# A change to a kernel

A Trainium2 kernel in raw Bass. Each change is traced through the code before it is run; then its result is given, and at the end why.

## The inputs

The reference program's inputs, by name, type and shape:

~~~text
L0_attn_x: float32 [1, 2048, 128]
L0_attn_Wq: float32 [128, 128]
L0_attn_Wk: float32 [128, 128]
L0_attn_Wv: float32 [128, 128]
L0_attn_Wo: float32 [128, 128]
L0_attn_gamma: float32 [128]
L0_attn_beta: float32 [128]
L0_ffn_ln1_w: float32 [128]
L0_ffn_ln2_w: float32 [128]
L0_ffn_Wq: float32 [128, 128]
L0_ffn_bq: float32 [128]
L0_ffn_Wk: float32 [128, 32]
L0_ffn_bk: float32 [32]
L0_ffn_Wv: float32 [128, 32]
L0_ffn_bv: float32 [32]
L0_ffn_qn_w: float32 [8]
L0_ffn_kn_w: float32 [8]
L0_ffn_Wg: float32 [8, 8]
L0_ffn_bg: float32 [8]
L0_ffn_Wo: float32 [128, 128]
L0_ffn_bo: float32 [128]
L0_ffn_Wr: float32 [128, 8]
L0_ffn_br: float32 [8]
L0_ffn_W1: float32 [8, 128, 512]
L0_ffn_b1: float32 [8, 512]
L0_ffn_W2: float32 [8, 256, 128]
L0_ffn_b2: float32 [8, 128]
~~~

## The kernel

This version passes the check below. Parts that the changes do not touch are left out, as marked.

~~~python
import numpy as np
from contextlib import ExitStack
import concourse.bass as bass
from concourse import mybir
F32 = mybir.dt.float32
BF16 = mybir.dt.bfloat16
I32 = mybir.dt.int32
U32 = mybir.dt.uint32
ALU = mybir.AluOpType
ACT = mybir.ActivationFunctionType
AX = mybir.AxisListType.X
P = 128
S = 2048
T = S // P
NH, HD = 16, 8
NKV = 4
HG = 4
NA = NH // HG
NG = 2 * NA
CH = 512
NC = S // CH
BPC = CH // P
NE, HID = 8, 256
SCALE = float(HD) ** -0.5
PARTS = 3
STACK = PARTS * PARTS * HD
# ... lines 27 to 32 left out
NT = S // P + NE - 1
ROW = P + 1
YRING = 4
LAG = 2
# ... lines 37 to 44 stand in the diff
    d = BPC * c
    full = [(c, [(kb, 0, 0)]) for kb in range(d + 1)]
    return full + [(c, [(d + 1, P, 0), (d + 3, 3 * P, 3 * P)]), (c, [(d + 2, 2 * P, 0)])]
# ... lines 48 to 94 left out
ROUTED = n + 11
FFN_AT[ROUTED + 2] = [("N", 0)]
FFN_AT[ROUTED + 4] = [("B", 0)]
SCATTER = ROUTED + 5
EXPERTS = SCATTER + 3
# ... lines 100 to 146 left out
for k in range((NT + BPC - 1) // BPC):
    MOE_AT.setdefault(MOE0 - 3 + 4 * k, []).append(("E", k))
for j in range(NT + 2):
# ... lines 150 to 159 left out
def bank_uses():
# ... lines 161 to 165 left out
    for n in range(END):
# ... lines 167 to 178 left out
        for name, k in works(n):
            if name == "M":
                if k < NT:
                    out.append((("up", k), 4, "D"))
# ... lines 183 to 194 left out
READ = {r: {key: i for i, key in enumerate([k for k, b, x in USES if x == r])} for r in ("A", "D")}
def before_use():
    out, last = {}, {}
    for key, bank, reader in USES:
        out[key] = last.get(bank)
        last[bank] = key
    return out
BEFORE_USE = before_use()
F_W, F_B, F_COS, F_SIN, F_COL, F_QK = 0, 192, 384, 448, 512, 520
NF = 536
# ... lines 205 to 213 stand in the diff
        def sem(name):
            return ctx.enter_context(nc.semaphore(name))
        XN = sb("XN", [P, T, P])
        QA = sb("QA", [P, NBUF, NC, HG, CH], BF16)
# ... lines 218 to 223 left out
        AOA = sb("AOA", [P, T, P])
        FC = sb("FC", [P, 4, CH])
# ... lines 226 to 228 left out
        CON = sb("CON", [P, NK])
# ... lines 230 to 240 left out
        HS = sb("HS", [P, 3, BPC * 20])
        SHB = sb("SHB", [1, 2, P], BF16)
        MP = sb("MP", [P, HG * T, NC])
        NM = sb("NM", [P, HG * BPC])
# ... lines 245 to 251 stand in the diff
        POS = sb("POS", [P, T], U32)
        EIDF = sb("EIDF", [P, NT])
        EID = sb("EID", [P, NT], I32)
        YIF = sb("YIF", [P, NT])
        YI = sb("YI", [P, NT], U32)
        ID = CON[:, K_ID:K_ID + P]
        TRI = CON[:, K_TRI:K_TRI + P]
        EARLIER = CON[:, K_EARLIER:K_EARLIER + (T + 1) * NE]
        BEFORE = CON[:, K_BEFORE:K_BEFORE + NE * NE].rearrange("p (a e) -> p a e", a=NE)
        RANK = CON[:, K_RANK:K_RANK + NE]
        TOK = CON[:, K_TOK:K_TOK + T]
        SPARE = CON[:, K_SPARE:K_SPARE + NT]
# ... lines 264 to 270 stand in the diff
        HBG, KNS, HGAMMA, HBETA = (HALF[:, i:i + 1] for i in range(4))
        def flat(stack, b, dt=F32):
            f = stack[:, b, :, :, :].rearrange("p c h s -> p (c h s)")
            return f.bitcast(F32) if dt is F32 else f
        q2, k2 = flat(QA, 2), flat(KA, 2)
# ... lines 276 to 282 left out
        SP3 = [flat(s, 2, BF16)[:, half + i * PARTS * CH:half + (i + 1) * PARTS * CH]
               .rearrange("p (i n) -> p i n", i=PARTS) for s in (QA, KA) for i in range(2)]
        KS3 = flat(QA, 2, BF16)[:, half + 2 * PARTS * CH:half + 2 * PARTS * CH + 2 * PARTS * P]\
# ... lines 286 to 294 stand in the diff
        vf = VF[:, :, :].rearrange("p t n -> p (t n)")
# ... lines 296 to 303 stand in the diff
        k0 = flat(KA, 0)
# ... lines 305 to 310 stand in the diff
        YN = AOF[:, :, 0:P]
        TH = flat(QA, 2)[:, 0:S].rearrange("p (t n) -> p t n", t=T)
        RS = flat(QA, 2)[:, S:2 * S].rearrange("p (t n) -> p t n", t=T)
        PS = ctx.enter_context(nc.psum_tensor("PS", [P, 8, CH], F32))
        QP = [nc.dram_tensor(f"q_parts_{c}", [PARTS, NG, HD, HG, CH], BF16, kind="Internal").ap() for c in range(NC)]
        KPA = [nc.dram_tensor(f"k_parts_{c}", [PARTS, NA, HD, HG, CH], BF16, kind="Internal").ap() for c in range(NC)]
        KPF = [nc.dram_tensor(f"k_shared_{c}", [PARTS, NKV, HD, CH], BF16, kind="Internal").ap() for c in range(NC)]
        XGD = nc.dram_tensor("expert_tokens", [NT * P, ROW], F32, kind="Internal").ap()
        YD = nc.dram_tensor("expert_outputs", [S + NT * P, P], F32, kind="Internal").ap()
# ... lines 320 to 351 left out
        s_fl = sem("bank_filled")
        s_ra = sem("bank_read_by_scalar")
        s_rd = sem("bank_read_by_vector")
        s_sc = sem("scores_ready")
        s_ex = sem("probabilities_ready")
# ... lines 357 to 362 left out
        s_rl = sem("denominators_inverted")
        s_mm = sem("max_scores_ready")
        s_mr = sem("max_scores_read")
# ... lines 366 to 374 stand in the diff
        s_gt = sem("gated_output_ready")
        s_q2 = sem("ffn_squares_ready")
        s_m2 = sem("ffn_mean_squares_ready")
# ... lines 378 to 380 left out
        s_cb = sem("tile_counts_ready")
        s_pos = sem("places_ready")
        s_eid = sem("tile_experts_ready")
# ... lines 384 to 389 stand in the diff
        s_yl = [sem(f"expert_outputs_loaded_{c}") for c in range(NC)]
        s_xr = sem("x_reloaded")
        s_v4 = sem("first_variances_ready")
# ... lines 393 to 402 left out
        def filled(engine, key):
            engine.wait_ge(s_fl, FILL[key] + 1)
        def read(engine, key):
            sems = {"A": s_ra, "D": s_rd}
            engine.wait_ge(sems[READER[key]], READ[READER[key]][key] + 1)
# ... lines 408 to 415 left out
        def _(sp):
            xv = x[0].rearrange("(t p) n -> p t n", p=P)
            sp.dma_start(XN[:, 0:4, :], xv[:, 0:4, :]).then_inc(s_x[0], 16)
            sp.dma_start(CON[:, :], const).then_inc(s_kc, 16)
            for c in range(1, NC):
                sp.dma_start(XN[:, 4 * c:4 * c + 4, :], xv[:, 4 * c:4 * c + 4, :]).then_inc(s_x[c], 16)
            sp.dma_start(LAT[:, :], late).then_inc(s_lc, 16)
            def ones(b):
                sp.dma_start(KA[STACK:ROWS, b, :, :, :].rearrange("p c h (t s) -> p (c h t) s", s=P),
                             ONEB[:, :].unsqueeze(1).broadcast_to([2, NC * HG * BPC, P])).then_inc(s_one, 16)
            def constant_shift(b):
                for i in range(2):
                    sp.dma_start(QA[STACK + i:STACK + i + 1, b, :, :, :].rearrange("p c h (t s) -> p (c h t) s", s=P),
                                 SHB[:, i, :].unsqueeze(1).broadcast_to([1, NC * HG * BPC, P])).then_inc(s_cs, 16)
# ... lines 430 to 435 left out
            r = PARTS * HD
            def load(slot, c):
                b, g = slot % NBUF, SLOT_GROUP[slot]
                for j in range(PARTS):
                    sp.dma_start(QA[r * j:r * (j + 1), b, c, :, :].rearrange("p h s -> p (h s)"),
                                 QP[c][j, g].rearrange("d h s -> d (h s)").unsqueeze(1)
                                 .broadcast_to([HD, PARTS, HG * CH])).then_inc(s_st[b][c], 16)
                for j in range(PARTS):
# ... lines 444 to 449 left out
            def store_ffn(c):
# ... lines 451 to 454 left out
                for i in range(PARTS):
# ... lines 456 to 462 left out
            for c in range(NC):
                store_ffn(c)
                sp.wait_ge(s_wr[c % STAGED], 16 * (c // STAGED + 1))
                sp.wait_ge(s_wk[c % 2], 16 * PARTS * (c // 2 + 1))
# ... lines 467 to 474 left out
                    load(2, c)
            for m in range(2 * NC, 3 * NC):
                sp.wait_ge(s_wr[m % STAGED], 16 * (m // STAGED + 1))
# ... lines 478 to 485 stand in the diff
                read(sp, ("T", k))
                for i in range(2):
                    sp.dma_start(QA[STACK + i:STACK + i + 1, b, c, :, :].rearrange("p h (t s) -> p (h t) s", s=P),
                                 MROW[i * n:(i + 1) * n, k % 2, :]).then_inc(s_sh[b][c], 16)
            def event(name, k):
                if name == "load":
                    sp.wait_ge(s_sc, 2 * (at(k - NBUF, NS - 1) + 1))
                    for c in range(NC):
                        load(k, c)
                    if k == FFN_SLOT:
# ... lines 496 to 505 stand in the diff
                if name == "experts":
                    if k == 0:
                        sp.wait_ge(s_sc, 2 * at(FFN_SLOT + 1, 0))
# ... lines 509 to 515 stand in the diff
                    sp.wait_ge(s_mv, 16 * T)
                    sp.wait_ge(s_sc, 2 * (at(NG - 2, LAST[2]) + 1))
                    sp.dma_start(XS, XGD.rearrange("(j p) n -> p j n", p=P)).then_inc(s_xs, 16)
                if name == "y":
                    for a in range(YRING):
                        sp.wait_ge(s_y[a], 16 * ((NT + YRING - 1 - a) // YRING))
                    yv = YD[0:S].rearrange("(t p) n -> p t n", p=P)
                    for c in range(NC):
                        sp.dma_start(YN[:, 4 * c:4 * c + 4, :], yv[:, 4 * c:4 * c + 4, :]).then_inc(s_yl[c], 16)
                if name == "x":
                    sp.wait_ge(s_sc, 2 * (at(NG - 2, NS - 1) + 1))
                    for i in range(2):
# ... lines 528 to 534 stand in the diff
                event(name, k)
            ov = out[0].rearrange("(t p) n -> p t n", p=P)
            for c in range(NC):
# ... lines 538 to 541 left out
        def _(gp):
            n_links = [0]
            def link(ins):
                n_links[0] += 1
                ins.then_inc(s_g, 1)
                gp.wait_ge(s_g, n_links[0])
            gp.memset(MHALF[:, :], -0.5).then_inc(s_half, 1)
            gp.memset(ONEB[:, :], 1.0).then_inc(s_1b, 1)
            for b in range(2):
                link(gp.memset(VA[:, b, :, :, :].rearrange("p t h n -> p (t h) n"), 0.0))
                gp.memset(VA[:, b, :, :, VW + HD:VW + HD + 1].rearrange("p t h n -> p (t h) n"), 1.0).then_inc(s_vz, 1)
            gp.wait_ge(s_half, 1)
            gp.wait_ge(s_vz, 2)
            def power(out_, in_, n, ready, number, done):
                gp.wait_ge(ready, number)
                gp.tensor_tensor(out_, in_, MHALF[:, 0:n], ALU.pow).then_inc(done, 1)
# ... lines 558 to 563 left out
            def rope_second(c):
# ... lines 565 to 569 left out
                read(gp, ("P", 2 * c + 1))
                if c >= 1:
                    gp.wait_ge(s_qk, c)
                link(gp.tensor_tensor(r2, qk[:, :, :, 0:H2], sin.unsqueeze(2).broadcast_to(shape), ALU.mult))
                link(gp.tensor_tensor(tmp, qk[:, :, :, H2:HD], cos.unsqueeze(2).broadcast_to(shape), ALU.mult))
                gp.tensor_tensor(r2, r2, tmp, ALU.add).then_inc(s_r2, 1)
            def keep_values(c):
                v = QKV[:, c % 2, :, 160:192]
                for b in range(2):
                    gp.tensor_copy(VA[:, b, tiles(c), :, VW:VW + HD],
                                   v[:, :, b * HD:(b + 1) * HD].unsqueeze(2).broadcast_to([P, BPC, HG, HD]))\
                      .then_inc(s_va, 1)
                gp.tensor_copy(VF[:, tiles(c), :], v).then_inc(s_vf, 1)
            def build_values(slot):
                g = SLOT_GROUP[slot]
                gp.wait_ge(s_pv, at(slot - 2, NS - 1) + 1)
                dst = VA[:, slot % 2, :, :, VW:VW + HD]
                if g < NKV:
                    gp.wait_ge(s_vf, NC)
                    src = VF[:, :, g * HD:(g + 1) * HD].unsqueeze(2).broadcast_to([P, T, HG, HD])
                else:
                    read(gp, ("AV", NC - 1))
                    src = VXA[:, :, (g - NA) * 32:(g - NA + 1) * 32].rearrange("p t (h d) -> p t h d", h=HG)
                gp.tensor_copy(dst, src).then_inc(s_va, 1)
            def masks(n):
                s = SEQ[n][1]
                for p in range(2):
                    gp.wait_ge(s_ex, 2 * n + p + 1)
                    for kb, q0, col0 in STEPS[s][1]:
                        v = PR[:, (2 * n + p) % RING, :, col0:col0 + P]
                        gp.affine_select(out=v, in_=v, compare_op=ALU.is_ge, fill=0.0, base=0,
# ... lines 601 to 612 left out
            def biased(c):
                filled(gp, ("X", NC - 1))
                gp.wait_ge(s_lc, 16)
                gp.tensor_tensor(XN[:, tiles(c), :], XN[:, tiles(c), :],
                                 LAT[:, L_BO:L_BO + P].unsqueeze(1).broadcast_to([P, BPC, P]), ALU.add).then_inc(s_xb, 1)
            gate_at = {n + 9: k for n, ws in FFN_AT.items() for w, k in ws if w == "O"}
            first_at = {n - 2: k for n, ws in LN_AT.items() for _, k in ws}
            for n in range(END):
# ... lines 621 to 629 left out
                if n == 20:
                    link(gp.memset(ZERO[:, :], 0.0))
                    gp.sem_inc(s_zz, 1)
# ... lines 633 to 640 left out
                if SCATTER <= n < SCATTER + T:
                    t = n - SCATTER
                    if t == 0:
# ... lines 644 to 649 stand in the diff
                    k = first_at[n]
                    power(ST[:, 5, tiles(k)], ST[:, 4, tiles(k)], BPC, s_v4, k + 1, s_d4)
                for w, j in MOE_AT.get(n, ()):
                    if w == "M" and j >= 2:
                        i = j - 2
                        if i == 0:
                            gp.wait_ge(s_yi, 1)
                        read(gp, ("y", i))
                        gp.indirect_dma_start(YD, bass.IndirectOffsetOnAxis(YI[:, i:i + 1], 0), YS[:, i % YRING, :], None)\
                          .then_inc(s_y[i % YRING], 16)
        @block.scalar
        def _(act):
            act.dma_start(FRC[:, :], front).then_inc(s_fc, 16)
            def turned(c):
                filled(act, ("X", c))
                act.activation(XTF[:, c * CH:(c + 1) * CH], PS[:, BANK["X", c], :], ACT.Copy).then_inc(s_ra, 1)
            def squares(c):
                read(act, ("P", 2 * c + 1))
# ... lines 668 to 671 left out
            def first_part(n):
                key, dst, factor = source(n)
                filled(act, key)
                if n < 2 * NC and n % 2 and n // 2 >= 2:
                    act.wait_ge(s_wk[n // 2 % 2], 16 * PARTS * (n // 2 // 2))
# ... lines 677 to 682 left out
                act.activation(dst[:, 0, :], PS[:, BANK[key], 0:w], ACT.Copy, scale=factor).then_inc(s_hi, 1)
# ... lines 684 to 692 left out
            def values_first(c):
                filled(act, ("AV", c))
                act.wait_ge(s_lo, 2 * NC)
                act.activation(VXA[:, BPC * c:BPC * (c + 1), :].rearrange("p t (g d) -> p t g d", d=HD),
                               PS[:, BANK["AV", c], :].rearrange("p (t d g) -> p t g d", t=BPC, d=HD), ACT.Copy)\
                   .then_inc(s_ra, 1)
            def work(name, k):
                key = (name, k)
                bank = PS[:, BANK[key], :] if key in BANK else None
# ... lines 702 to 715 left out
                if name == "O":
                    filled(act, key)
                    if k >= 1:
                        filled(act, ("W", k - 1))
                    act.activation(O1T, bank, ACT.Copy).then_inc(s_ra, 1)
                if name == "G":
                    filled(act, key)
                    if k >= 1:
                        act.wait_ge(s_gt, k)
                    act.activation(GE, bank, ACT.Tanh, bias=HBG, scale=0.5).then_inc(s_ra, 1)
                if name == "W":
                    read(act, key)
# ... lines 728 to 731 left out
                if name == "H":
                    filled(act, key)
                    if k >= 1:
                        filled(act, ("R", k - 1))
                    act.activation(XTC, bank, ACT.Copy, scale=col(C_LN2)).then_inc(s_ra, 1)
                if name == "E":
                    filled(act, key)
                    if k >= 3:
                        filled(act, ("up", BPC * (k - 2) - 1))
                    w = P * min(BPC, NT - BPC * k)
                    act.activation(XG[:, k % 3, 0:w], bank[:, 0:w], ACT.Copy, scale=col(C_LN2)).then_inc(s_ra, 1)
                if name == "L":
                    filled(act, key)
# ... lines 745 to 754 stand in the diff
                        if 2 * n + p >= RING:
                            act.wait_ge(s_pv, (2 * n + p - RING) // 2 + 1)
                        act.wait_ge(s_sc, 2 * n + p + 1)
                        if n == 0 and p == 0:
                            act.wait_ge(s_const, 1)
                        w = width(SEQ[n][1])
# ... lines 761 to 767 stand in the diff
                           .then_inc(s_fs, 1)
                for name, k in works(n):
                    work(name, k)
        @block.tensor
        def _(pe):
            def free(key):
# ... lines 774 to 778 left out
                elif READER[before] in ("A", "D"):
                    read(pe, before)
            def strips(out_, weights, moving, start=True, stop=True):
                for r in range(0, P, STRIP):
                    last = pe.matmul(out_[r:r + STRIP], weights[:, r:r + STRIP], moving, start=start, stop=stop)
                return last
            def turn_xn(c):
                pe.wait_ge(s_xn, c + 1)
                for i in range(BPC):
                    last = pe.transpose(PS[:, BANK["X", c], i * P:(i + 1) * P], XN[:, BPC * c + i, :], ID)
                last.then_inc(s_fl, 1)
            def project(k):
                c = k // 2
                read(pe, ("X", c))
                pe.wait_ge(s_wn, 1)
                for i in range(2):
                    t = 2 * k + i
                    last = strips(PS[:, BANK["P", k], i * 192:(i + 1) * 192], XTF[:, t * P:(t + 1) * P], WN[:, :])
                last.then_inc(s_fl, 1)
            def turn_q(c):
                pe.wait_ge(s_qk, c + 1)
                for i in range(BPC):
                    last = pe.transpose(PS[:, BANK["Q", c], i * P:(i + 1) * P],
                                        RQ[:, i, :], ID)
                last.then_inc(s_fl, 1)
            def turn_k(c):
                pe.transpose(PS[:, BANK["K", c], 0:P],
                             RK, ID).then_inc(s_fl, 1)
            def max_unit(unit):
# ... lines 808 to 812 left out
                bank = PS[:, 4 + u % 2, :]
# ... lines 814 to 816 left out
                for r in range(0, P, STRIP):
                    q = qb % BPC * P + r
                    last = pe.matmul(bank[r:r + STRIP, 0:w], QA[0:STACK, b, c, hh, q:q + STRIP],
                                     KA[0:STACK, b, kc, hh, 0:w], start=True, stop=True)
                last.then_inc(s_mm, 1)
            def loaded(slot, c):
                b = slot % NBUF
                pe.wait_ge(s_st[b][c], 16 * 2 * PARTS * (slot // NBUF + 1))
            def scores(n, p):
# ... lines 826 to 831 left out
                else:
                    pe.wait_ge(s_ex, 2 * (n - 1) + p + 1)
# ... lines 834 to 841 left out
                for k in range(2):
                    hh = 2 * p + k
                    for kb, q0, start in parts:
                        for r in range(0, P, STRIP):
                            key = kb % BPC * P + r
                            last = pe.matmul(PS[r:r + STRIP, hh, start:start + CH - q0],
                                             KA[0:ROWS, b, kb // BPC, 0 if ffn else hh, key:key + STRIP],
                                             QA[0:ROWS, b, c, hh, q0:CH], start=True, stop=True)
                last.then_inc(s_sc, 1)
            def values(n):
# ... lines 852 to 862 left out
                pe.wait_ge(s_ex, 2 * n + 2)
                if s in DIAGONAL:
                    pe.wait_ge(s_mk, masked(n))
                for kb, q0, start in parts:
                    for hh in range(HG):
                        last = pe.matmul(PS[STRIP * hh:STRIP * hh + 2 * VW, 6, q0:CH],
# ... lines 869 to 872 left out
            def turn(k):
                pe.wait_ge(s_oe, k + 1)
                free(("turn", k))
                for i in range(BPC):
                    last = pe.transpose(PS[:, 7, i * P:(i + 1) * P], OT[:, k % 2, i * P:(i + 1) * P], ID)
# ... lines 878 to 904 stand in the diff
                    expert(k)
                    return
                key = (name, k)
                bank = PS[:, BANK[key], :]
# ... lines 909 to 917 left out
                if name in ("AQ", "AK"):
                    pe.wait_ge(s_lc, 16)
                    read(pe, ("X", k))
                    strips(bank, WA[:, 0 if name == "AQ" else 1, :], XTF[:, k * CH:(k + 1) * CH]).then_inc(s_fl, 1)
                if name == "AV":
                    for i in range(BPC):
                        t = BPC * k + i
                        last = strips(bank[:, i * P:(i + 1) * P], XTF[:, t * P:(t + 1) * P], WA[:, 2, :])
# ... lines 926 to 930 left out
                if name == "O":
                    read(pe, turn_of(FFN_SLOT, k))
# ... lines 933 to 935 left out
                if name == "G":
                    read(pe, ("O", k))
                    strips(bank, LAT[:, L_WG:L_WG + P], O1T).then_inc(s_fl, 1)
                if name == "W":
                    pe.wait_ge(s_gt, k + 1)
                    pe.wait_ge(s_const, 2)
                    for i in range(BPC):
                        last = strips(bank[:, i * P:(i + 1) * P], O1T[:, i * P:(i + 1) * P], WOH)
# ... lines 944 to 949 left out
                if name == "R":
                    read(pe, ("H", k))
                    for i in range(BPC):
                        last = strips(bank[:, i * NE:(i + 1) * NE], XTC[:, i * P:(i + 1) * P], LAT[:, L_WR:L_WR + NE])
# ... lines 954 to 958 left out
                if name == "B":
                    pe.wait_ge(s_cb, 1)
                    strips(bank[:, 0:(T + 1) * NE], CB, EARLIER, stop=False)
                    strips(bank[:, 0:T * NE], TRI, LG[:, 3, :, :].rearrange("p t e -> p (t e)"), start=False)\
                        .then_inc(s_fl, 1)
                if name == "E":
                    pe.wait_ge(s_xs, 16)
                    for i in range(min(BPC, NT - BPC * k)):
# ... lines 967 to 973 left out
            def project_first(c, bank):
                read(pe, ("L", c))
# ... lines 976 to 1005 left out
            for c in (2, 3):
                pe.wait_ge(s_ex, 2 * N)
                project_first(c, c - 2)
        @block.vector
        def _(dve):
            n_links = [0]
            def link(ins):
                n_links[0] += 1
                ins.then_inc(s_v, 1)
                dve.wait_ge(s_v, n_links[0])
# ... lines 1016 to 1024 left out
            def statistics(c):
                dve.wait_ge(s_x[c], 16)
                moments(lambda t: XN[:, t, :], c)
                dve.tensor_scalar(ST[:, 0, tiles(c)], MV[:, tiles(c), 1], 1e-5, None, ALU.add).then_inc(s_var, 1)
            def normed(c):
# ... lines 1030 to 1036 left out
                dve.tensor_scalar(ST[:, 2, tiles(c)], ST[:, 2, tiles(c)], 1e-6, None, ALU.add).then_inc(s_ms, 1)
            def evict(c):
# ... lines 1039 to 1043 left out
                for i in range(BPC):
# ... lines 1045 to 1051 left out
                    if i % 2:
                        last.then_inc(s_rd, 1)
# ... lines 1054 to 1076 left out
            def head_norm(c):
# ... lines 1078 to 1080 left out
                scale = HS[:, 1, :].rearrange("p (t h) -> p t h", t=BPC)
# ... lines 1082 to 1089 left out
            def remainder(n):
# ... lines 1091 to 1095 left out
                dve.scalar_tensor_tensor(RES[:, n % 2, 0:w], PS[:, BANK[key], 0:w], factor, dst[:, 0, :],
                                         ALU.mult, ALU.subtract).then_inc(s_res, 1)
                dve.wait_ge(s_res, n + 1)
                dve.sem_inc(s_rd, 1)
            def split(n):
# ... lines 1101 to 1105 left out
                dve.tensor_tensor(dst[:, 2, :], rest, dst[:, 1, :], ALU.subtract).then_inc(s_lo, 1)
            dve.memset(PS[:, 6, :], 0.0).then_inc(s_b6, 1)
# ... lines 1108 to 1110 left out
            dve.tensor_scalar(WN[:, :], FRC[:, F_W:F_W + 192], col(C_LN1), None, ALU.mult).then_inc(s_wn, 1)
# ... lines 1112 to 1125 left out
            dve.tensor_scalar(KNS, col(C_KN), SCALE, None, ALU.mult).then_inc(s_const, 1)
# ... lines 1127 to 1143 left out
            dve.tensor_scalar(WOH, WOH, 0.5, None, ALU.mult).then_inc(s_const, 1)
            def max_unit(unit):
# ... lines 1146 to 1151 left out
                bank = PS[:, 4 + u % 2, 0:w]
                if kc == qb // BPC:
                    dve.tensor_tensor_reduce(out=bank, in0=bank, in1=CON[:, K_CM + CH - w:K_CM + CH], scale=1.0, scalar=NEG,
                                             op0=ALU.add, op1=ALU.max, accum_out=top).then_inc(s_mr, 1)
                else:
                    dve.reduce_max(top, bank, AX).then_inc(s_mr, 1)
            def shift_parts(k):
# ... lines 1159 to 1162 left out
                if k >= 1:
                    filled(dve, ("T", k - 1))
                dve.tensor_reduce(NM[:, :], MP[:, m * c:m * (c + 1), 0:c + 1], AX, ALU.max, negate=True).then_inc(s_ch, 1)
# ... lines 1166 to 1168 left out
                dve.tensor_tensor(NMR[:, 1, :], NM[:, :], NMR[:, 0, :], ALU.subtract).then_inc(s_nm, 1)
            def copy_out(j):
                slot, c = CHUNKS[GROUPS[j][-1]]
                dve.wait_ge(s_pv, at(slot, LAST[c]) + 1)
                if j >= 2:
                    filled(dve, ("turn", j - 2))
                dve.tensor_copy(OT[:, j % 2, :], PS[:, 6, :]).then_inc(s_oe, 1)
            def normalise(j):
                filled(dve, ("turn", j))
                o = PS[:, 7, :].rearrange("p (k h n) -> p k h n", k=BPC, h=HG)
# ... lines 1179 to 1181 left out
                for k in GROUPS[j]:
# ... lines 1183 to 1186 left out
                    else:
                        dst = AOA[:, tiles(c), (g - NA) * 32:(g - NA + 1) * 32]
                    last = dve.tensor_tensor(dst.rearrange("p t (h d) -> p t h d", h=HG), o[:, :, :, first:first + HD],
                                             RL[:, j % 2, PLACE[k], :, :].unsqueeze(3).broadcast_to([P, BPC, HG, HD]),
                                             ALU.mult)
                last.then_inc(s_rd, 1)
            def router():
                lg = LG[:, 0, :, :]
                rank = RANK.unsqueeze(1).broadcast_to([P, T, NE])
                link(dve.tensor_reduce(MX[:, 0, :], lg, AX, ALU.max))
                mx = MX[:, 0, :].unsqueeze(2).broadcast_to([P, T, NE])
                link(dve.tensor_tensor(LG[:, 1, :, :], lg, mx, ALU.is_equal))
                link(dve.tensor_tensor(LG[:, 2, :, :], LG[:, 1, :, :], rank, ALU.mult))
                link(dve.tensor_reduce(MX[:, 1, :], LG[:, 2, :, :], AX, ALU.max))
                mx1 = MX[:, 1, :].unsqueeze(2).broadcast_to([P, T, NE])
                dve.tensor_tensor(LG[:, 3, :, :], LG[:, 2, :, :], mx1, ALU.is_equal).then_inc(s_oh, 1)
            def places(bank):
# ... lines 1204 to 1206 left out
                link(dve.tensor_tensor(more, count.unsqueeze(2).broadcast_to([P, NE, T]),
                                       J128.unsqueeze(1).broadcast_to([P, NE, T]), ALU.is_gt))
                link(dve.tensor_reduce(tiles_, more, AX, ALU.add))
                before = LG[:, 2, 0:NE, :]
                link(dve.tensor_tensor(before, tiles_.unsqueeze(1).broadcast_to([P, NE, NE]), BEFORE, ALU.mult))
                link(dve.tensor_reduce(first, before, AX, ALU.add))
                link(dve.tensor_tensor(end, first, tiles_, ALU.add))
                link(dve.tensor_scalar(first, first, float(P), None, ALU.mult))
                dve.tensor_tensor(LG[:, 0, :, :], bank[:, 0:T * NE].rearrange("p (t e) -> p t e", t=T),
                                  first.unsqueeze(1).broadcast_to([P, T, NE]), ALU.add).then_inc(s_rd, 1)
                read(dve, ("B", 0))
                link(dve.tensor_tensor(LG[:, 0, :, :], LG[:, 0, :, :], LG[:, 3, :, :], ALU.mult))
                link(dve.tensor_reduce(POSF[:, :], LG[:, 0, :, :], AX, ALU.add))
                dve.tensor_copy(POS[:, :], POSF[:, :]).then_inc(s_pos, 1)
            def tile_experts():
                end = CNT[:, 3, :]
                link(dve.tensor_tensor(EQ, TILE.unsqueeze(2).broadcast_to([P, NT, NE]),
# ... lines 1224 to 1236 stand in the diff
                number = XS[:, :, P]
                link(dve.tensor_scalar(YIF[:, :], number, 0.0, None, ALU.is_equal))
                link(dve.tensor_tensor(YIF[:, :], YIF[:, :], SPARE, ALU.mult))
                link(dve.tensor_tensor(YIF[:, :], YIF[:, :], number, ALU.add))
                link(dve.tensor_scalar(YIF[:, :], YIF[:, :], -1.0, None, ALU.add))
                dve.tensor_copy(YI[:, :], YIF[:, :]).then_inc(s_yi, 1)
            def work(name, k):
                key = (name, k)
                bank = PS[:, BANK[key], :] if key in BANK else None
# ... lines 1246 to 1258 left out
                if name == "T":
                    filled(dve, key)
# ... lines 1261 to 1264 left out
                    dve.tensor_copy(MROW[:, k % 2, :], bank[0:2 * HG * BPC, 0:P]).then_inc(s_rd, 1)
                if name == "W":
                    filled(dve, key)
                    dve.wait_ge(s_xb, NC)
                    xn = XN[:, tiles(k), :].rearrange("p t n -> p (t n)")
                    dve.tensor_tensor(xn, bank, xn, ALU.add).then_inc(s_rd, 1)
                if name == "R":
                    filled(dve, key)
                    dve.tensor_tensor(LG[:, 0, tiles(k), :], bank[:, 0:BPC * NE].rearrange("p (t e) -> p t e", t=BPC),
                                      LAT[:, L_BR:L_BR + NE].unsqueeze(1).broadcast_to([P, BPC, NE]), ALU.add)\
                       .then_inc(s_rd, 1)
                    if k == NC - 1:
                        read(dve, key)
                        router()
                if name == "N":
                    filled(dve, key)
                    dve.tensor_copy(CB, bank[:, 0:1].broadcast_to([P, P])).then_inc(s_rd, 1)
                    read(dve, key)
                    dve.sem_inc(s_cb, 1)
                if name == "B":
                    filled(dve, key)
# ... lines 1286 to 1302 stand in the diff
                        read(dve, ("G", k))
                        dve.scalar_tensor_tensor(O1T, GE, 1.0, O1T, ALU.add, ALU.mult).then_inc(s_gt, 1)
                for w, k in FFN_AT.get(n - 2, ()):
                    if w == "W":
                        dve.wait_ge(s_q2, k + 1)
                        link(dve.tensor_reduce(ST[:, 6, tiles(k)], SQX.rearrange("p (t n) -> p t n", t=BPC), AX, ALU.add))
                        dve.tensor_scalar(ST[:, 6, tiles(k)], ST[:, 6, tiles(k)], 1.0 / P, 1e-6, ALU.mult, ALU.add)\
                           .then_inc(s_m2, 1)
                for w, k in FFN_AT.get(n - 3, ()):
                    if w == "W":
                        dve.wait_ge(s_r6, k + 1)
                        for t in range(BPC * k, BPC * (k + 1)):
                            last = dve.tensor_scalar(H2T[:, t, 0:P], XN[:, t, :], ST[:, 7, t:t + 1], None, ALU.mult)
                        last.then_inc(s_h2, 1)
                for w, k in LN_AT.get(n + 3, ()):
                    read(dve, turn_of(NG - 1, k))
                    moments(lambda t: AOA[:, t, :], k)
                    dve.tensor_scalar(ST[:, 4, tiles(k)], MV[:, tiles(k), 1], 1e-5, None, ALU.add).then_inc(s_v4, 1)
                for w, k in LN_AT.get(n + 1, ()):
                    dve.wait_ge(s_d4, k + 1)
                    if k >= 2:
                        filled(dve, ("L", k - 2))
                    for i in range(BPC):
                        t = BPC * k + i
                        last = dve.tensor_scalar(LNO[:, k % 2, i, :], AOA[:, t, :], MV[:, t, 0:1], ST[:, 5, t:t + 1],
                                                 ALU.subtract, ALU.mult)
                    last.then_inc(s_ln, 1)
            def silu(c):
                dve.wait_ge(s_fs, c + 1)
                dve.scalar_tensor_tensor(TH[:, tiles(c), :], TH[:, tiles(c), :], 1.0, XN[:, tiles(c), :], ALU.add, ALU.mult)\
# ... lines 1333 to 1337 left out
            for n in range(END):
# ... lines 1339 to 1349 left out
                late(n)
                for name, k in works(n):
                    work(name, k)
                if n == at(NG - 1, NS - 1):
                    for c in range(NC):
                        dve.wait_ge(s_yl[c], 16)
                        dve.tensor_tensor(XN[:, tiles(c), :], XN[:, tiles(c), :], YN[:, tiles(c), :], ALU.add).then_inc(s_f, 1)
                if n == N + 1:
                    silu(0)
# ... lines 1359 to 1370 stand in the diff
                    tile_experts()
                if n == MOE0 - 2:
                    output_rows()
# ... lines 1374 to 1376 left out
            for c in range(NC):
# ... lines 1378 to 1380 left out
                dve.tensor_tensor(RS[:, tiles(c), :], PS[:, bank, :].rearrange("p (t n) -> p t n", t=BPC), TH[:, tiles(c), :],
                                  ALU.mult).then_inc(s_rs, 1)
                dve.wait_ge(s_rs, c + 1)
                dve.tensor_tensor(RS[:, tiles(c), :], RS[:, tiles(c), :], XR[c // 2][:, tiles(c % 2), :], ALU.add).then_inc(s_o, 1)
_INS = ['L0_attn_x', 'L0_attn_Wq', 'L0_attn_Wk', 'L0_attn_Wv', 'L0_attn_Wo', 'L0_attn_gamma', 'L0_attn_beta',
        'L0_ffn_ln1_w', 'L0_ffn_ln2_w', 'L0_ffn_Wq', 'L0_ffn_bq', 'L0_ffn_Wk', 'L0_ffn_bk', 'L0_ffn_Wv',
        'L0_ffn_bv', 'L0_ffn_qn_w', 'L0_ffn_kn_w', 'L0_ffn_Wg', 'L0_ffn_bg', 'L0_ffn_Wo', 'L0_ffn_bo',
        'L0_ffn_Wr', 'L0_ffn_br', 'L0_ffn_W1', 'L0_ffn_b1', 'L0_ffn_W2', 'L0_ffn_b2']
def rope_tables():
    inv = (np.float32(1.0) / np.float32(10000.0) ** (np.arange(0, HD, 2, dtype=np.float32) / np.float32(HD)))
    f = np.arange(S, dtype=np.float32)[:, None] * inv.astype(np.float32)[None, :]
    return np.cos(f).astype(np.float32), np.sin(f).astype(np.float32)
def by_partition(table):
    return table.reshape(T, P, -1).transpose(1, 0, 2).reshape(P, -1)
def pack_front(i):
    a = np.zeros((P, NF), np.float32)
    a[:, F_W:F_W + 192] = np.concatenate([i["L0_ffn_Wq"], i["L0_ffn_Wk"], i["L0_ffn_Wv"]], 1)
    a[:, F_B:F_B + 192] = np.concatenate([i["L0_ffn_bq"], i["L0_ffn_bk"], i["L0_ffn_bv"]])[None, :]
# ... lines 1399 to 1401 left out
    cols = [i["L0_ffn_ln1_w"], i["L0_attn_gamma"], i["L0_attn_beta"], i["L0_ffn_ln2_w"], np.tile(i["L0_ffn_bg"], NH),
            np.tile(np.repeat(i["L0_ffn_qn_w"], HG), NA), np.tile(i["L0_ffn_kn_w"], NH)]
    for n, c in enumerate(cols):
        a[:, F_COL + n] = c
    a[:, F_QK:F_QK + 2 * HD] = np.concatenate([i["L0_ffn_qn_w"], i["L0_ffn_kn_w"]])[None, :]
    return a
def pack_late(i):
    a = np.zeros((P, NL), np.float32)
    def by_dim(w):
        return w.T.reshape(P, NA, HG, HD).transpose(0, 1, 3, 2).reshape(P, P)
    a[:, L_WA:L_WA + 4 * P] = np.concatenate([by_dim(i["L0_attn_Wq"]), by_dim(i["L0_attn_Wk"]), i["L0_attn_Wv"].T,
# ... lines 1413 to 1420 left out
def pack_const():
    a = np.zeros((P, NK), np.float32)
    p = np.arange(P)
    a[:, K_ID:K_ID + P] = np.eye(P)
    a[:, K_TRI:K_TRI + P] = p[None, :] > p[:, None]
    a[:, K_CM + CH - P:K_CM + CH] = np.where(p[None, :] > p[:, None], NEG, 0.0)
    for t in range(1, T + 1):
        for e in range(NE):
            a[:, K_EARLIER + t * NE + e] = (p < t * NE) & (p % NE == e)
    e = np.arange(NE)
    a[:, K_BEFORE:K_BEFORE + NE * NE] = (e[None, :] < e[:, None]).reshape(1, -1)
    a[:, K_RANK:K_RANK + NE] = NE - e[None, :]
    a[:, K_TOK:K_TOK + T] = P * np.arange(T)[None, :] + p[:, None] + 1
# ... lines 1434 to 1440 stand in the diff
    from concourse.bass_utils import run_bass_kernel_spmd as _run
# ... lines 1442 to 1450 stand in the diff
        args.append(nc.dram_tensor(f"in_{name}", a.shape, mybir.dt.from_np(a.dtype), kind="ExternalInput").ap())
    out = nc.dram_tensor("out_0", (1, S, P), F32, kind="ExternalOutput").ap()
    build(nc, *args, out)
    r = _run(nc, [arrays], core_ids=[0])
    return r.results[0]["out_0"]
~~~

## The check

Each version is built for the chip and then run in the instruction-level simulator with its race detector on. The run must end, and the outputs must be finite and agree with the reference within bounds. A version can fail by a data race, a semaphore race, a deadlock, NaN or inf, wrong values, a read of memory that it has not written, or a refusal by the build. The simulator fills memory that was never written with NaN and refuses most reads of bytes that still belong to an earlier tile.

## Change 1, to the kernel above

~~~diff
--- before.py
+++ after.py
@@ -37,8 +37,9 @@
 RING = 7
 NBUF = 3
 STAGED = 4
-WRING = 7
-WROW = 2 * HID + 2 * P
+WRING = 6
+E_W2, E_B1, E_B2 = 2 * HID, 2 * HID + 2 * P, 2 * HID + 2 * P + 4
+WROW = E_B2 + P
 SLOT_GROUP = [0, 1, 4, 2, 5, 3, 6, 7]
 SLOT_OF = [SLOT_GROUP.index(NA + a) for a in range(NA)]
 def chunk_steps(c):
@@ -205,9 +206,9 @@
 C_LN1, C_GAMMA, C_BETA, C_LN2, C_BG, C_QN, C_KN = range(7)
 L_WA, L_WO, L_WG, L_BO, L_WR, L_BR = 0, 512, 640, 768, 896, 904
 NL = 912
-K_ID, K_TRI, K_CM, K_EARLIER, K_BEFORE, K_RANK, K_TOK, K_SPARE, K_TILE, K_J, K_OWN = 0, 128, 256, 768, 904, 968, 976, 992, 1015, 1038, 1054
-NK = 1062
-def build(nc, x, front, late, const, W12, b1, b2, out):
+K_ID, K_TRI, K_CM, K_EARLIER, K_BEFORE, K_RANK, K_TOK, K_SPARE, K_TILE, K_J = 0, 128, 256, 768, 904, 968, 976, 992, 1015, 1038
+NK = 1054
+def build(nc, x, front, late, const, W12, out):
     with ExitStack() as ctx:
         def sb(name, shape, dt=F32):
             return ctx.enter_context(nc.sbuf_tensor(name, shape, dt))
@@ -245,7 +246,7 @@
         NMR = sb("NMR", [P, 2, HG * BPC], BF16)
         MROW = sb("MROW", [2 * HG * BPC, 2, P], BF16)
         RL = sb("RL", [P, 2, 2, BPC, HG])
-        B12 = sb("B12", [PARTS * NE, 5 * P], BF16)
+        HB = sb("HB", [P, 2, 2])
         MX = sb("MX", [P, 2, T])
         CNT = sb("CNT", [P, 4, NE])
         POSF = sb("POSF", [P, T])
@@ -264,7 +265,6 @@
         TILE = CON[:, K_TILE:K_TILE + NT]
         WOH = LAT[:, L_WO:L_WO + P]
         J128 = CON[:, K_J:K_J + T]
-        OWN = CON[0:PARTS * NE, K_OWN:K_OWN + NE]
         WA = LAT[:, L_WA:L_WA + 4 * P].rearrange("p (a n) -> p a n", a=4)
         def col(i):
             return FRC[:, F_COL + i:F_COL + i + 1]
@@ -286,9 +286,6 @@
             .rearrange("p (a i n) -> p a i n", a=2, i=PARTS)
         RES = FC
         XTF = AOA[:, :, :].rearrange("p t n -> p (t n)")
-        BF = AOA[0:NE, 0:5, :].rearrange("p t n -> p (t n)")
-        BP = AOA[0:NE, 5:13, :].rearrange("p t n -> p (t n)")[:, 0:5 * P * PARTS // 2].bitcast(BF16)\
-            .rearrange("p (i n) -> p i n", i=PARTS)
         O1T, GE, SQX, XTC = (FC[:, i, :] for i in range(4))
         H2T = AOF
         vx = VXA[:, :, :].rearrange("p t n -> p (t n)")
@@ -296,8 +293,7 @@
         CB = vf[:, 0:P]
         EQ = vf[:, P:P + NT * NE].rearrange("p (j e) -> p j e", j=NT)
         LG = vx[:, 0:4 * T * NE].rearrange("p (a t e) -> p a t e", a=4, t=T)
-        TE = vx[0:PARTS * NE, 4 * T * NE:4 * T * NE + NT * P // 2].bitcast(BF16).rearrange("p (j n) -> p j n", j=NT)
-        WS = [flat(QA, 2)[:, i * WROW:(i + 1) * WROW] for i in range(5)]
+        WS = [flat(QA, 2)[:, i * WROW:(i + 1) * WROW] for i in range(4)]
         WS += [flat(KA, 2)[:, i * WROW:(i + 1) * WROW] for i in range(2)]
         XG = flat(KA, 2)[:, 2048:2048 + 3 * CH].rearrange("p (a n) -> p a n", a=3)
         XS = flat(QA, 0)[:, 0:NT * ROW].rearrange("p (t n) -> p t n", t=NT)
@@ -305,6 +301,7 @@
         LNO = k0[:, 0:2 * CH].rearrange("p (a t n) -> p a t n", a=2, t=BPC)
         LNT = k0[:, 1024:1024 + S]
         SG = FC[:, 0, :].rearrange("p (a n) -> p a n", a=2)
+        UA = FC[:, 1, :].rearrange("p (a n) -> p a n", a=2)
         UT = FC[:, 2, :].rearrange("p (a n) -> p a n", a=2)
         YS = FC[:, 3, :].rearrange("p (a n) -> p a n", a=YRING)
         XR = [f[:, 3 * 1024:4 * 1024].rearrange("p (t n) -> p t n", n=P) for f in (flat(QA, 0), k0)]
@@ -366,9 +363,6 @@
         s_mz = sem("maxima_cleared")
         s_ch = sem("maxima_reduced")
         s_nm = sem("shift_parts_ready")
-        s_bl = sem("expert_biases_loaded")
-        s_bp = sem("expert_bias_parts_ready")
-        s_bs = sem("expert_bias_parts_stacked")
         s_zz = sem("zeros_built")
         s_zd = sem("expert_tokens_zeroed")
         s_xb = sem("xn_biased")
@@ -384,6 +378,8 @@
         s_mv = sem("tokens_moved")
         s_xs = sem("expert_tokens_loaded")
         s_we = [sem(f"expert_weights_loaded_{a}") for a in range(WRING)]
+        s_hb = sem("expert_gate_bias_halved")
+        s_ua = sem("expert_bias_added")
         s_yi = sem("output_rows_ready")
         s_us = sem("expert_sigmoid_ready")
         s_y = [sem(f"expert_output_stored_{a}") for a in range(YRING)]
@@ -478,8 +474,6 @@
             load(2, 2)
             load(2, 3)
             ones(2)
-            sp.dma_start(BF[:, 0:4 * P], b1).then_inc(s_bl, 16)
-            sp.dma_start(BF[:, 4 * P:5 * P], b2).then_inc(s_bl, 16)
             def shift(k):
                 a, c = k // NC, k % NC
                 b, n = SLOT_OF[a] % NBUF, HG * BPC
@@ -496,10 +490,7 @@
                         constant_shift(k % NBUF)
                 if name == "shift":
                     shift(k)
-                if name == "biases":
-                    sp.wait_ge(s_bp, 1)
-                    for i in range(PARTS):
-                        sp.dma_start(B12[NE * i:NE * (i + 1), :], BP[:, i, :]).then_inc(s_bs, 16)
+                if name == "zeros":
                     sp.wait_ge(s_zz, 1)
                     sp.dma_start(XGD.rearrange("(j p) n -> p j n", p=P),
                                  ZERO[:, :].unsqueeze(1).broadcast_to([P, NT, ROW])).then_inc(s_zd, 16)
@@ -509,7 +500,7 @@
                         sp.wait_ge(s_eid, 1)
                     e = sp.value_load(EID[0:1, k:k + 1], min_val=0, max_val=NE - 1)
                     if k >= WRING:
-                        filled(sp, ("y", k - WRING))
+                        read(sp, ("y", k - WRING))
                     sp.dma_start(WS[k % WRING], W12[bass.ds(e, 1), :, :].rearrange("a p n -> p (a n)"))\
                       .then_inc(s_we[k % WRING], 16)
                 if name == "tokens":
@@ -528,7 +519,7 @@
                         sp.dma_start(XR[i], xv[:, 8 * i:8 * i + 8, :]).then_inc(s_xr, 16)
             events = [(at(j - NBUF, NS - 1) + 2, "load", j) for j in range(NBUF, NG)]
             events += [(n + 1, "shift", k) for n, ws in SHIFT_AT.items() for _, k in ws]
-            events += [(50, "biases", 0), (SCATTER + T + 1, "tokens", 0),
+            events += [(50, "zeros", 0), (SCATTER + T + 1, "tokens", 0),
                        (at(NG - 1, 7), "x", 0), (MOE0 + NT + 2, "y", 0)]
             events += [(EXPERTS + 1 if j < WRING else MOE0 + j - WRING + 3, "experts", j) for j in range(NT)]
             for _, name, k in sorted(events):
@@ -644,6 +635,7 @@
                         gp.wait_ge(s_pos, 1)
                         gp.wait_ge(s_zd, 16)
                         gp.wait_ge(s_h2, NC)
+                    gp.wait_ge(s_ex, 2 * n)
                     gp.indirect_dma_start(XGD, bass.IndirectOffsetOnAxis(POS[:, t:t + 1], 0), H2T[:, t, :], None)\
                       .then_inc(s_mv, 16)
                 if n in first_at:
@@ -745,10 +737,14 @@
                     act.activation(LNT[:, k * CH:(k + 1) * CH], bank, ACT.Identity, bias=HBETA, scale=HGAMMA)\
                        .then_inc(s_ra, 1)
                 if name == "M" and k < NT:
+                    act.wait_ge(s_hb, k + 1)
                     filled(act, ("up", k))
                     if k >= 2:
                         read(act, ("up", k - 2))
-                    act.activation(SG[:, k % 2, :], PS[:, 4, HID:2 * HID], ACT.Tanh, scale=0.5).then_inc(s_us, 1)
+                    for m in range(2):
+                        last = act.activation(SG[:, k % 2, m * P:(m + 1) * P], PS[:, 4, HID + m * P:HID + (m + 1) * P],
+                                              ACT.Tanh, bias=HB[:, k % 2, m:m + 1], scale=0.5)
+                    last.then_inc(s_us, 1)
             for n in range(END):
                 for p in range(2):
                     if n < N:
@@ -761,7 +757,7 @@
                         act.activation(PR[:, (2 * n + p) % RING, :, 0:w], PS[:, 2 * p:2 * p + 2, 0:w], ACT.Exp)\
                            .then_inc(s_ex, 1)
                 if n == at(NG - 1, NS - 1):
-                    filled(act, ("y", NT - 1))
+                    read(act, ("y", NT - 1))
                     for c in range(NC):
                         act.wait_ge(s_f, c + 1)
                         act.activation(TH[:, 4 * c:4 * c + 4, :], XN[:, 4 * c:4 * c + 4, :], ACT.Tanh, scale=0.5)\
@@ -878,27 +874,22 @@
                 last.then_inc(s_fl, 1)
             def expert(j):
                 if j < NT:
-                    if j == 0:
-                        pe.wait_ge(s_eid, 1)
-                        pe.wait_ge(s_bs, 16 * PARTS)
                     free(("up", j))
                     read(pe, ("E", j // BPC))
                     pe.wait_ge(s_we[j % WRING], 16 * (j // WRING + 1))
                     tokens = XG[:, j // BPC % 3, j % BPC * P:(j % BPC + 1) * P]
                     for m in range(2 * HID // P):
                         hidden = slice(m * P, (m + 1) * P)
-                        strips(PS[:, 4, hidden], B12[:, hidden], TE[:, j, :], stop=False)
-                        last = strips(PS[:, 4, hidden], WS[j % WRING][:, hidden], tokens, start=False)
+                        last = strips(PS[:, 4, hidden], WS[j % WRING][:, hidden], tokens)
                     last.then_inc(s_fl, 1)
                 if j >= 2:
                     i = j - 2
                     bank = PS[:, 7, 0:P]
                     free(("y", i))
                     read(pe, ("up", i))
-                    strips(bank, TE[:, i, :], B12[:, 4 * P:5 * P], stop=False)
                     for m in range(2):
                         last = strips(bank, UT[:, i % 2, m * P:(m + 1) * P],
-                                      WS[i % WRING][:, 2 * HID + m * P:2 * HID + (m + 1) * P], start=False, stop=m == 1)
+                                      WS[i % WRING][:, E_W2 + m * P:E_W2 + (m + 1) * P], start=m == 0, stop=m == 1)
                     last.then_inc(s_fl, 1)
             def work(name, k):
                 if name == "M":
@@ -1224,13 +1215,7 @@
                                        end.unsqueeze(1).broadcast_to([P, NT, NE]), ALU.is_ge))
                 link(dve.tensor_reduce(EIDF[:, :], EQ, AX, ALU.add))
                 link(dve.tensor_scalar(EIDF[:, :], EIDF[:, :], float(NE - 1), None, ALU.min))
-                link(dve.tensor_copy(EID[:, :], EIDF[:, :]))
-                r = PARTS * NE
-                link(dve.tensor_tensor(EQ[0:r], EIDF[0:r, :].unsqueeze(2).broadcast_to([r, NT, NE]),
-                                       TILE[0:r, 0:NE].unsqueeze(1).broadcast_to([r, NT, NE]), ALU.is_equal))
-                link(dve.tensor_tensor(EQ[0:r], EQ[0:r], OWN.unsqueeze(1).broadcast_to([r, NT, NE]), ALU.mult))
-                link(dve.tensor_reduce(YIF[0:r, :], EQ[0:r], AX, ALU.add))
-                dve.tensor_copy(TE, YIF[0:r, :].unsqueeze(2).broadcast_to([r, NT, P])).then_inc(s_eid, 1)
+                dve.tensor_copy(EID[:, :], EIDF[:, :]).then_inc(s_eid, 1)
             def output_rows():
                 dve.wait_ge(s_xs, 16)
                 dve.wait_ge(s_eid, 1)
@@ -1286,17 +1271,31 @@
                     places(bank)
                 if name == "M":
                     if k < NT:
+                        if k == 0:
+                            halve(0)
+                        filled(dve, ("up", k))
+                        dve.tensor_tensor(UA[:, k % 2, :].rearrange("p (m n) -> p m n", m=2),
+                                          PS[:, 4, 0:HID].rearrange("p (m n) -> p m n", m=2),
+                                          WS[k % WRING][:, E_B1:E_B1 + 2].unsqueeze(2).broadcast_to([P, 2, P]), ALU.add)\
+                           .then_inc(s_ua, 1)
+                        dve.wait_ge(s_ua, k + 1)
                         dve.wait_ge(s_us, k + 1)
                         if k >= 2:
                             filled(dve, ("y", k - 2))
-                        dve.scalar_tensor_tensor(UT[:, k % 2, :], SG[:, k % 2, :], 1.0, PS[:, 4, 0:HID],
+                        dve.scalar_tensor_tensor(UT[:, k % 2, :], SG[:, k % 2, :], 1.0, UA[:, k % 2, :],
                                                  ALU.add, ALU.mult).then_inc(s_rd, 1)
+                        if k + 1 < NT:
+                            halve(k + 1)
                     if k >= 2:
                         i = k - 2
                         filled(dve, ("y", i))
                         if i >= YRING:
                             dve.wait_ge(s_y[i % YRING], 16 * (i // YRING))
-                        dve.tensor_scalar(YS[:, i % YRING, :], PS[:, 7, 0:P], 0.5, None, ALU.mult).then_inc(s_rd, 1)
+                        dve.scalar_tensor_tensor(YS[:, i % YRING, :], PS[:, 7, 0:P], 0.5, WS[i % WRING][:, E_B2:E_B2 + P],
+                                                 ALU.mult, ALU.add).then_inc(s_rd, 1)
+            def halve(k):
+                dve.wait_ge(s_we[k % WRING], 16 * (k // WRING + 1))
+                dve.tensor_scalar(HB[:, k % 2, :], WS[k % WRING][:, E_B1 + 2:E_B1 + 4], 0.5, None, ALU.mult).then_inc(s_hb, 1)
             def late(n):
                 for w, k in FFN_AT.get(n - 2, ()):
                     if w == "G":
@@ -1359,12 +1358,6 @@
                 if n == N + 5:
                     silu(1)
                 if n == 56:
-                    dve.wait_ge(s_bl, 32)
-                    link(dve.tensor_scalar(BF[:, 4 * P:5 * P], BF[:, 4 * P:5 * P], 2.0, None, ALU.mult))
-                    link(dve.tensor_copy(BP[:, 0, :], BF))
-                    link(dve.tensor_tensor(BF, BF, BP[:, 0, :], ALU.subtract))
-                    link(dve.tensor_copy(BP[:, 1, :], BF))
-                    dve.tensor_tensor(BP[:, 2, :], BF, BP[:, 1, :], ALU.subtract).then_inc(s_bp, 1)
                     dve.wait_ge(s_kc, 16)
                     link(dve.tensor_copy(H2T[:, :, P], TOK))
                 if n == EXPERTS:
@@ -1434,7 +1427,6 @@
     a[:, K_SPARE:K_SPARE + NT] = P * np.arange(NT)[None, :] + p[:, None] + S + 1
     a[:, K_TILE:K_TILE + NT] = np.arange(NT)[None, :]
     a[:, K_J:K_J + T] = P * np.arange(T)[None, :]
-    a[0:PARTS * NE, K_OWN:K_OWN + NE] = p[0:PARTS * NE, None] % NE == e[None, :]
     return a
 def kernel(**inputs):
     import concourse.bacc as _bacc
@@ -1442,9 +1434,10 @@
     nc = _bacc.Bacc("TRN2", target_bir_lowering=False, num_devices=1)
     i = {name: np.ascontiguousarray(inputs[name]) for name in _INS}
     named = [("x", i["L0_attn_x"]), ("front", pack_front(i)), ("late", pack_late(i)), ("const", pack_const()),
-             ("W12", np.concatenate([i["L0_ffn_W1"], i["L0_ffn_W2"].reshape(NE, 2, P, P).transpose(0, 2, 1, 3)
-                                     .reshape(NE, P, 2 * P)], 2)),
-             ("b1", i["L0_ffn_b1"]), ("b2", i["L0_ffn_b2"])]
+             ("W12", np.concatenate([i["L0_ffn_W1"],
+                                     i["L0_ffn_W2"].reshape(NE, 2, P, P).transpose(0, 2, 1, 3).reshape(NE, P, 2 * P),
+                                     i["L0_ffn_b1"].reshape(NE, 4, P).transpose(0, 2, 1),
+                                     np.broadcast_to(i["L0_ffn_b2"][:, None, :], (NE, P, P))], 2))]
     arrays, args = {}, []
     for name, a in named:
         arrays[f"in_{name}"] = a
~~~

### Trace

1. The diff, in order.
   - Constants: `WRING` goes 7 to 6, `E_W2, E_B1, E_B2` = 512, 768, 772, and `WROW` = 900.
   - `K_OWN`, `OWN`, `B12`, `BF`, `BP`, `TE` and the inputs `b1`, `b2` go. `HB` [P,2,2] and `UA` (view of `FC[:,1,:]`) come.
   - `WS`: four slots in buffer 2 of `QA`, two in `KA`.
   - Semaphores: `s_bl`, `s_bp`, `s_bs` go; `s_hb`, `s_ua` come.
   - SP: bias loads go, "biases" becomes "zeros", and the weight reload waits `read` of y instead of `filled`.
   - Pool: `gp.wait_ge(s_ex, 2 * n)` before each scatter.
   - ACT: two Tanh with bias `HB`; the final wait becomes `read`.
   - PE: bias matmuls go from banks 4 and 7.
   - DVE: `s_eid` moves to the `EID` copy; `halve`, the `UA` add and the fused b2 add come; bias splitting goes.
   - Host: `W12` carries the biases, and the own-expert mask goes.

2. Does the row fit its layout? The host concatenates 512 + 256 + 4 + 128 = 900 columns, equal to `WROW`. One buffer of `QA` is 4·4·512 bf16, or 4096 fp32 words. Four slots end at 3600. The two `KA` slots end at 1800, below `XG` at 2048. The indices 0..5 match `WRING` = 6. SBUF use shrinks: `B12` took 1280 bytes and `HB` takes 16.

3. Is the arithmetic the same? `strips(PS[:, 4, hidden], WS..., tokens)` puts hidden unit m·128+p on partition p and tokens on the free axis. `b1.reshape(NE, 4, P).transpose(0, 2, 1)` gives [e, p, m] = b1[e, 128m+p], so columns 768–769 serve the linear half and 770–771 the gate half. Tanh gets 0.5·g + 0.5·b, `HB` being already halved. `UT` = (tanh+1)·(u+b), and y = 0.5·PSUM + b2, with b2 repeated on all partitions by `np.broadcast_to`. The values agree.

4. PE flags. For "up", each of the four column ranges is a single start-and-stop matmul per strip. A later start clears written-bits of the bank and quadrant but not data, and nothing accumulates there. For y, `start=m == 0, stop=m == 1`: in each 32-partition strip m=0 starts and m=1 adds, with no other start in between for that quadrant. The sums are right.

5. Can a weight slot be overwritten while read? For k=6 SP does `read(sp, ("y", 0))`, then loads `WS[0]`. Readers of expert 0 are PE for W1 (followed by `filled` of up 0, seen by DVE), PE for W2 (`filled` of y 0, seen by DVE), `halve(0)` (through `s_hb`, ACT, `s_us`, then DVE), the `UA` add (waited by `s_ua`), and the y step itself, which increments `s_rd`. All precede the load. For k=22 the wait is y 16, slot 4, and the same chain holds.

6. Does the shorter ring hang? DVE at step k runs `halve(k + 1)`, which waits for load k+1, which needs y(k-5), read at DVE step k-3. For k=5, load 6 needs y 0, read at step 2. For k=21, load 22 needs y 16, read at step 18. The first six loads carry event time `EXPERTS + 1`, and the later ones MOE0+j-3. "x" waits only on scores of slot 6. No cycle appears.

7. `HB` and `s_hb`. `halve(0)` runs before the first Tanh, and ACT waits `s_hb` ≥ k+1. `halve(k + 1)` overwrites what Tanh k-1 read, after DVE has waited `s_us` ≥ k+1. It is ordered. `s_us` rises only on the second Tanh, and ACT's queue is strict FIFO. `halve` is defined before the loop that calls it.

8. Removed producers. `s_eid` now rises on the `EID` copy, which SP and `output_rows` need. PE no longer reads `TE` or `B12`, so its two dropped waits have nothing left to guard. The zero fill still waits `s_zz`. `YIF` is rewritten in `output_rows` from `XS`. The extra Pool wait at n asks for probabilities of step n-1, which need no later Pool work.

9. `UA` over `GE`: the last `GE` read precedes `s_gt`, PE's "W", the router, the expert choice and thus up 0. DVE waits `s_ua` before reading `UA`. `UA[k%2]` of step k-2 was read before the `s_rd` that lets PE fill later banks. The bytes are ordered. Lines 226–228 are left out, but no printed view conflicts.

10. Operand rules. The `UA` add has one PSUM input and one SBUF broadcast; the y step likewise. Outputs are fp32 in SBUF. The Tanh bias is a [P,1] pointer. Nothing illegal appears.

11. Who reads bank 4 now, and when? Formerly DVE touched `PS[:, 4, 0:HID]` only in the `UT` step, after `dve.wait_ge(s_us, k + 1)`, so after Tanh had finished. Now DVE does `filled(dve, ("up", k))` and at once reads `PS[:, 4, 0:HID]` into `UA`; the `s_us` wait comes after. ACT does `act.wait_ge(s_hb, k + 1)`, `filled(act, ("up", k))`, `read(act, ("up", k - 2))`, then reads `PS[:, 4, HID + m * P:...]`. At k=0, `halve(0)` finishes, then PE's one increment releases both engines. At k=10 the same: `halve(10)` was done in step 9, and up 8 was read long before. At k=22 the same.

12. Does any wait separate the two? ACT never waits on `s_ua`, and DVE waits `s_us` only after its read. The columns 0–255 and 256–511 are disjoint, but both lie in one 2 KiB bank and all four quadrants. The Trainium skill's PSUM page says ScalarE and VectorE reads of one bank and quadrant collide even on disjoint columns, with reads against reads included, and that hardware does not arbitrate. So the pair is an unordered bank conflict, repeated 23 times.

13. Could PE add another conflict on bank 4? `free(("up", j))` waits for `s_rd` of up j-1, raised by the `UT` step, after both `s_ua` and `s_us`. PE is kept off. Bank 7 has DVE as y's only reader, and PE waits through `free(("y", i))`. The final `read(act, ("y", NT - 1))` keeps `TH` from overwriting b2 bytes.

14. Weighing. Layout, values, ring reuse and waits all close. The one open place is the `UA` add against Tanh on bank 4, released by the same `s_fl` count with nothing between. Whether the race detector counts two reads of different columns is the remaining doubt. The forecast is a PSUM bank conflict first met at expert tile 0.

Verdict before the run: it fails with a data race (chance of passing: 40 in 100).

### Result

The version failed with a data race.

~~~text
PsumBankConflict: PSUM bank conflict (core 0): Activation READ(PS) and the earlier DVE READ(PS) both use PSUM bank 4, partitions 0-31, and nothing orders them: the earlier instruction is DVE instruction #1319 and engine Activation is only synchronized with DVE instructions through #1318.
Prior Instruction I-17763 : DVE TensorTensor wait:S[bank_filled]>=87 out=[dt.float32@FC_set+512:[[2048, 128], [1, 256]]] in=[dt.float32@PS_set+2048:[[4096, 128], [1, 256]], dt.float32@QA_set+8960:[[12288, 128], [1, 2], [0, 128]]] op=AluOpType.add  update:S[expert_bias_added]++1
Current Instruction I-3154 : ACT Activation wait:S[bank_filled]>=87 out=[dt.float32@FC_set:[[2048, 128], [1, 128]]] in=[dt.float32@PS_set+2304:[[4096, 128], [1, 128]], dt.float32@HB_set:[[4, 128], [1, 1]], 0.5, 0] func=ActivationFunctionType.Tanh 
~~~

## Trying a fix

Steps 11 and 12 found it. DVE instruction #1319 (I-17763) is the `UA` add on `PS_set+2048`; Activation I-3154 is the Tanh on `PS_set+2304`. Both wait only for `bank_filled` >= 87, so the early add needs `s_us` before it.

~~~diff
--- before.py
+++ after.py
@@ -1275,4 +1275,5 @@
                             halve(0)
                         filled(dve, ("up", k))
+                        dve.wait_ge(s_us, k + 1)
                         dve.tensor_tensor(UA[:, k % 2, :].rearrange("p (m n) -> p m n", m=2),
                                           PS[:, 4, 0:HID].rearrange("p (m n) -> p m n", m=2),
@@ -1280,5 +1281,4 @@
                            .then_inc(s_ua, 1)
                         dve.wait_ge(s_ua, k + 1)
-                        dve.wait_ge(s_us, k + 1)
                         if k >= 2:
                             filled(dve, ("y", k - 2))
~~~

With the `s_us` wait moved up, both Tanh reads of bank 4 end before the `UA` add starts, and PE refills only after the `UT` step. DVE already waited for this count in the same step, and ACT never waits for `s_ua`, so no new cycle arises. `UA` keeps its own wait. The remaining risk is a second fault in the shorter weight ring or left-out lines, hidden until now; steps 5 to 9 speak against it. Chance of passing: 88 in 100.

The patched version passed the check.

The pass confirms in the simulator that the moved `s_us` wait orders the bank 4 reads; the patched version was not run on a chip. It cures the fault, giving up the overlap of the `UA` add with Tanh. "Both wait only for `bank_filled` >= 87" is too strong: ACT also does `act.wait_ge(s_hb, k + 1)`, raised before the add. An ACT wait on `s_ua` is another place to mend, untested.

## Why change 1 failed

The deciding rule is in the Trainium skill's PSUM page: ScalarE and VectorE reads of one bank and 32-partition quadrant at the same time collide, even on disjoint columns.

In the starting kernel, DVE's first bank 4 read of an expert tile was the `UT` step, behind `dve.wait_ge(s_us, k + 1)`.

A chip would be harmed wherever the reads overlap: the page measured error 1004 and mostly wrong data for colliding readers. Overlap is possible, since nothing orders the two reads; this was not run.

The trace in hindsight. The forecast was right, by the reported cause. Steps 11 and 12 decided the case. Step 12 holds, and so does step 11 but for one point: no printed wait puts `halve(0)` before PE's increment. In either order the two reads stay unordered. In step 10 "likewise" is loose: the y step's SBUF input is a plain slice of `WS`, which the host filled with repeated rows, and not a broadcast view.

Recounted: rows of 900, slots ending at 3600 and 1800, 23 tiles from 16 + 8 - 1, load 22 waiting on y 16 in slot 4.

Step 13 rested partly on left-out lines, since `free` and `bank_uses` are only partly printed. Step 4 took the strip width from an unprinted constant.

The result settles step 14's doubt: two reads of different columns are counted. The patched version's pass supports the other closures in the simulator only.

To carry over. When a change adds an access, read or write, to a PSUM bank and quadrant that another engine also accesses, look for a wait or a chain of waits that orders the two accesses. A shared wait on the filling matmul does not order two readers against each other, even for disjoint columns.
